# A change to a kernel

A Trainium2 kernel in raw Bass for eight cores. Each change is traced through the code before it is run; then its result is given, and at the end why.

## The inputs

From the reference program:

~~~python
kernel_name = 'mk_macaron_d1_jaxref_1024_57edb3'
def setup_inputs(seed: int = 0):
    np.random.seed(seed)
    _w = jnp.asarray
    def _L0_attn_setup():
        import jax, jax.numpy as jnp
        import numpy as np
        MAX_DIST = 8
        GUIDANCE_WEIGHT = 0.4
        EPS_MAG = 1e-06
        EPS_COS = 1e-08
        EPS_WSUM = 1e-08
        key = jax.random.key(seed)
        k1, k2 = jax.random.split(key)
        embeddings = jax.random.normal(k1, (4, 2048, 1024), dtype=jnp.float32)
        guidance_trajectories = jax.random.normal(k2, (512, 1024), dtype=jnp.float32)
        return {'embeddings': embeddings, 'guidance_trajectories': guidance_trajectories}
    _L0_attn_in = _L0_attn_setup()
    def _L0_ffn_setup():
        import jax, jax.numpy as jnp
        import numpy as np
        EPS = 1e-08
        def _ternary_linear(x, w):
            alpha = jnp.mean(jnp.abs(w))
            w_t = jnp.sign(w) * (jnp.abs(w) > 0.5 * alpha).astype(w.dtype)
            w_q = w + jax.lax.stop_gradient(w_t - w)
            d = x.shape[-1]
            rms = jnp.sqrt(jnp.sum(x * x, axis=-1, keepdims=True)) / jnp.sqrt(jnp.asarray(d, x.dtype))
            x_norm = x / (rms + EPS)
            return jnp.einsum('bsd,fd->bsf', x_norm, w_q)
        key = jax.random.key(seed)
        k1, k2, k3 = jax.random.split(key, 3)
        d_model, d_ff = (1024, 4096)
        B, S = (4, 4096)
        x = jax.random.normal(k1, (B, S, d_model), dtype=jnp.float32)
        w_up = jax.random.normal(k2, (d_ff, d_model), dtype=jnp.float32) * 0.02
        w_down = jax.random.normal(k3, (d_model, d_ff), dtype=jnp.float32) * 0.02
        return {'x': x, 'w_up': w_up, 'w_down': w_down}
    _L0_ffn_in = _L0_ffn_setup()
    _d = {
        "L0_attn_embeddings": _L0_attn_in["embeddings"],
        "L0_attn_guidance_trajectories": _L0_attn_in["guidance_trajectories"],
        "L0_ffn_w_up": _L0_ffn_in["w_up"],
        "L0_ffn_w_down": _L0_ffn_in["w_down"],
    }
    _x0 = _d["L0_attn_embeddings"]
    _d["L0_attn_embeddings"] = jax.random.normal(jax.random.fold_in(jax.random.key(seed), 1), (8, 4096, 1024), dtype=_x0.dtype)
    del _x0
    return _d
~~~

## The kernel

This version passes the check below. Parts that the changes do not touch are left out, as marked.

~~~python
import numpy as np
import concourse.bass as bass
import concourse.mybir as mybir
from concourse.bass_utils import run_bass_kernel_spmd
F32 = mybir.dt.float32
BF16 = mybir.dt.bfloat16
FP8 = mybir.dt.float8e4
AF = mybir.ActivationFunctionType
ALU = mybir.AluOpType
AX = mybir.AxisListType
S, D, G, F = 4096, 1024, 512, 4096
NCORE = 8
B = 256
DT, FT, GT = D // 128, F // 128, G // 128
NP = FT // 2
NQ = DT // 2
def wait(e, sem, value):
    if value > 0:
        e.wait_ge(sem, value)
def build(T=S):
    NB = T // B
    nc = bass.Bass("TRN2", target_bir_lowering=False)
    x_hbm = nc.dram_tensor("xT", [D, T], F32, kind="ExternalInput").ap()
    out_hbm = nc.dram_tensor("out", [D, T], F32, kind="ExternalOutput").ap()
    guid_hbm = nc.dram_tensor("guid", [G, D], F32, kind="ExternalInput").ap()
    guidT_hbm = nc.dram_tensor("guidT", [D, G], F32, kind="ExternalInput").ap()
    wup_hbm = nc.dram_tensor("wupP", [8 * 128, 4096], F32, kind="ExternalInput").ap()
    wdn_hbm = nc.dram_tensor("wdnP", [8 * 128, 4096], F32, kind="ExternalInput").ap()
    x_blk = x_hbm.rearrange("(t p) n -> p t n", p=128)
    out_blk = out_hbm.rearrange("(t p) n -> p t n", p=128)
    ARENA = 212544
    base, _ = nc.bump_sbuf(ARENA)
    off = [0]
    offs = {}
    def sb(name, cols, dtype, at=None):
        nbytes = cols * mybir.dt.size(dtype)
        if at is None:
            off[0] = (off[0] + 31) // 32 * 32
            at = off[0]
            off[0] += nbytes
        offs[name] = at
        return nc.alloc_sbuf_tensor_at(name, [128, cols], dtype, offset=base + at).ap()
    def tiles(ap, n):
        return ap.rearrange("p (t n) -> p t n", t=n)
    w8u = tiles(sb("w8u", DT * F, FP8), DT)
    w8d = tiles(sb("w8d", FT * D, FP8), DT)
    gsTf = sb("gsT", DT * G, F32)
    gsT = tiles(gsTf, DT)
    gd = tiles(sb("gd", GT * D, F32), GT)
    xn_h = sb("xn_h", DT * B, BF16)
    xn_l = sb("xn_l", DT * B, BF16)
    g_h = tiles(sb("g_h", FT * B, BF16), FT)
    g_l = tiles(sb("g_l", FT * B, BF16), FT)
    X = [sb(f"X{i}", DT * B, F32) for i in range(2)]
    cb = sb("cb", DT * B, F32)
    sq = sb("sq", DT * B, F32)
    dl = sb("dl", DT * B, F32)
    QTf = sb("QT", GT * B, F32, at=offs["dl"])
    QT = tiles(QTf, GT)
    YW = B + 8
    lnf = sb("ln", DT * YW, F32)
    ln = tiles(lnf, DT)
    P = [sb(f"P{i}", G, F32) for i in range(2)]
    gsq = sb("gsq", DT * G, F32, at=offs["gd"])
    tern = sb("tern", 4096, FP8, at=offs["P0"])
    junk = tiles(sb("junk", 8 * 512, BF16, at=offs["ln"]), 8)
    acc = sb("acc", 2 * B, F32)
    sA = sb("sA", B, F32)
    sB = sb("sB", B, F32)
    g32 = [sb(f"g32_{i}", 2 * B, F32) for i in range(2)]
    fA = sb("fA", B, F32)
    fB = sb("fB", B, F32)
    sS = sb("sS", B, F32)
    mg = sb("mg", B, F32)
    t2w = sb("t2w", YW, F32)
# ... lines 76 to 92 left out
    cols = {n: sb(n, 2, F32) for n in ("mgc", "t2c", "imc", "anc", "rc", "mx", "nb", "sm", "be")}
    assert off[0] <= ARENA, f"SBUF over budget: {off[0]}"
    UP_AT = [offs["g_h"], offs["g_l"], offs["gsT"], offs["gd"], offs["X0"], offs["sq"],
             offs["w8d"], offs["w8d"] + 16384]
    assert offs["X1"] == offs["X0"] + 8192 and offs["dl"] == offs["sq"] + 8192
    up = [sb(f"up{i}", 4096, F32, at=at) for i, at in enumerate(UP_AT)]
    dn = [sb(f"dn{i}", 4096, F32, at=UP_AT[2 + i]) for i in range(4)]
    SUMS = [4, 5, 0, 6, 1, 7, 2, 3]
    bank = [nc.alloc_psum_tensor(f"bank{i}", [128, 512], F32).ap() for i in range(8)]
    M, O, ST, SIM, IB = bank[0:2], bank[2:4], bank[4], bank[5:7], bank[7]
    NC = 135
    INF = [IB, SIM[0], SIM[1], IB]
    FIRST = 29
    def sem(name):
        return nc.alloc_semaphore(name)
    s_const, s_band = sem("constants_made"), sem("bands_masked")
    s_wu = [sem(f"wup_piece_{i}") for i in range(8)]
    s_wd = [sem(f"wdn_piece_{i}") for i in range(8)]
    s_wr = {i: sem(f"wdn_piece_again_{i}") for i in range(4, 8)}
    s_guid, s_guidT = sem("guid_loaded"), sem("guidT_loaded")
    s_cb, s_res = sem("x_loaded_for_norm"), [sem(f"x_loaded_residual_{i}") for i in range(2)]
    s_out = [sem(f"out_stored_{i}") for i in range(2)]
    s_ramp, s_abs, s_absd = sem("ramps_scaled"), sem("wup_abs_sums"), sem("wdn_abs_sums")
    s_absh = sem("wup_last_abs_sums")
    s_th, s_thp, s_tu, s_td = sem("threshold_steps"), sem("threshold_spread"), sem("wup_ternary"), sem("wdn_ternary")
    s_gsq, s_gt, s_gn, s_grt, s_gi, s_gs = (sem("guid_squares"), sem("guid_square_tree"), sem("guid_norms_pe"),
                                           sem("guid_norm_root"), sem("guid_inverse"), sem("guid_scaled"))
    s_mm1, s_mm2, s_ssq = sem("first_matmul_pair"), sem("second_matmul_pair"), sem("gelu_square_sums")
    s_gelu, s_gsqr, s_rt = sem("gelu_pair"), sem("gelu_squared_pair"), sem("gelu_rms_root")
    s_hi, s_lo, s_acc = sem("gelu_high_pair"), sem("gelu_low_pair"), sem("gelu_square_added")
    s_sc, s_evm, s_x = sem("out_scale_steps"), sem("out_scaled_pair"), sem("residual_added_pair")
    s_xn, s_xh, s_xl = sem("rows_normalised"), sem("rows_high"), sem("rows_low")
    s_t1, s_m1, s_c1, s_q1, s_u1, s_v1, s_r1, s_a1 = (
        sem("n1_row_tree"), sem("n1_mean_pe"), sem("n1_centred"), sem("n1_squared"), sem("n1_square_tree"),
        sem("n1_var_pe"), sem("n1_roots"), sem("n1_scale_steps"))
    s_t2, s_m2, s_c2, s_q2, s_u2, s_v2, s_r2, s_a2 = (
        sem("n2_row_tree"), sem("n2_mean_pe"), sem("n2_centred"), sem("n2_squared"), sem("n2_square_tree"),
        sem("n2_var_pe"), sem("n2_roots"), sem("n2_scale_steps"))
    s_ta, s_ma, s_ca, s_qa, s_ua, s_va, s_ra, s_aa = (
        sem("na_row_tree"), sem("na_mean_pe"), sem("na_centred"), sem("na_squared"), sem("na_square_tree"),
        sem("na_var_pe"), sem("na_root"), sem("na_scale"))
    s_ln, s_lnc, s_dl, s_dq, s_ud, s_mag = (sem("ln_rows"), sem("ln_carried"), sem("steps_taken"),
                                           sem("steps_squared"), sem("step_square_tree"), sem("magnitudes_pe"))
    s_mr, s_th2 = sem("magnitude_roots"), sem("magnitude_tanh")
    s_tk = sem("tanh_carried")
    s_al, s_cc, s_y, s_yc, s_u, s_iw = (sem("alpha_steps"), sem("column_steps"), sem("weighted_steps"),
                                        sem("weighted_carried"), sem("window_sums"), sem("weight_sums"))
    s_sim, s_mx, s_nb, s_exp, s_rs, s_be, s_bd = (sem("sims_tile"), sem("sims_max"), sem("sims_bias"), sem("exp_tile"),
                                                  sem("exp_inverse"), sem("beta"), sem("band_scaled"))
    s_qt, s_qe, s_qf, s_inf, s_ie, s_iv = (sem("q_tile"), sem("q_evacuated"), sem("q_carried"), sem("influence_pair"),
                                          sem("influence_steps"), sem("attention_added"))
    def f1(b):
        return 0 if b == 0 else 2 * b - 1
    def f2(b):
        return 2 * b + 2 if b < NB - 1 else 2 * NB - 1
    def pairs(x):
        return x.rearrange("p (t n) -> p t n", t=2)
    def wide(x, n):
        return x.unsqueeze(1).to_broadcast([128, n, B])
    def sync_prog(e):
        def rows(w, g):
            return w[g * 128:(g + 1) * 128, :]
# ... lines 155 to 168 left out
        e.wait_ge(s_td, 6)
        e.dma_start(out=tiles(X[0], DT), in_=x_blk[:, :, 0:B]).then_inc(s_res[0], 16)
        for g in (6, 7):
            e.wait_ge(s_td, 2 * (g - 2) + 2)
            e.dma_start(out=dn[g - 6], in_=rows(wdn_hbm, g)).then_inc(s_wr[g], 16)
        e.wait_ge(s_td, 14)
        e.dma_start(out=gsT, in_=guidT_hbm.rearrange("(t p) g -> p t g", p=128)).then_inc(s_guidT, 16)
        e.wait_ge(s_td, 16)
        e.wait_ge(s_gs, 1)
        e.dma_start(out=gd, in_=guid_hbm.rearrange("(t p) d -> p t d", p=128)).then_inc(s_guid, 16)
        for i in range(0, NB):
            if i + 1 < NB:
                b = i + 1
                if b >= 2:
                    e.wait_ge(s_out[b % 2], 16 * (b // 2))
                e.dma_start(out=tiles(X[b % 2], DT),
                            in_=x_blk[:, :, b * B:(b + 1) * B]).then_inc(s_res[b % 2], 16)
            if i + 2 < NB:
                b = i + 2
                e.wait_ge(s_xl, f1(b - 1) + 1)
                e.dma_start(out=tiles(cb, DT), in_=x_blk[:, :, b * B:(b + 1) * B]).then_inc(s_cb, 16)
            if i >= 0:
                e.wait_ge(s_x, 4 * f2(i) + 4)
                e.dma_start(out=out_blk[:, :, i * B:(i + 1) * B], in_=tiles(X[i % 2], DT)).then_inc(s_out[i % 2], 16)
        for k in range(2):
            e.wait_ge(s_out[k], 16 * ((NB + 1 - k) // 2))
    def gpsimd_prog(e):
        e.memset(ones, 1.0 / D).then_inc(s_const, 1)
        e.memset(eps5, 1e-5).then_inc(s_const, 1)
        e.memset(tiny, 1e-30).then_inc(s_const, 1)
        e.iota(bandC, pattern=[[-1, 128]], base=7, channel_multiplier=1,
               allow_small_or_imprecise_dtypes=True).then_inc(s_const, 1)
        e.iota(bandP, pattern=[[-1, 8]], base=-121, channel_multiplier=1,
               allow_small_or_imprecise_dtypes=True).then_inc(s_const, 1)
        e.iota(j8, pattern=[[0, 8]], base=-1, channel_multiplier=1,
               allow_small_or_imprecise_dtypes=True).then_inc(s_const, 1)
        e.iota(s8, pattern=[[1, 8]], base=-1, channel_multiplier=0,
               allow_small_or_imprecise_dtypes=True).then_inc(s_const, 1)
        e.wait_ge(s_ramp, 3)
        e.affine_select(out=bandC, in_=bandC, pattern=[[-1, 128]], compare_op=ALU.is_ge, fill=0.0,
# ... lines 209 to 224 left out
    def vector_prog(e):
# ... lines 226 to 247 left out
        def threshold(k, n):
            e.tensor_reduce(thr[:, 0:1], wsum[:, 64 * k:64 * k + 64], AX.X, ALU.add).then_inc(s_th, 1)
            e.wait_ge(s_thp, k + 1)
            e.tensor_scalar_mul(thr[:, 1:2], ST[:, 0:1], 0.5 * D / float(F * D)).then_inc(s_th, 1)
            e.wait_ge(s_th, n + 2)
            e.tensor_scalar_mul(thr[:, 2:3], thr[:, 1:2], -1.0).then_inc(s_th, 1)
            e.wait_ge(s_th, n + 3)
        def ternary(g, src, dst, done):
            if g:
                e.wait_ge(done, 2 * g)
            e.tensor_scalar(tern, src, thr[:, 2:3], None, ALU.is_lt, saturate=False).then_inc(done, 1)
            e.wait_ge(done, 2 * g + 1)
            n_t = dst.shape[1]
            e.scalar_tensor_tensor(dst, tiles(src, n_t), thr[:, 1:2], tiles(tern, n_t),
                                   ALU.is_gt, ALU.subtract, saturate=False).then_inc(done, 1)
        def ternary_up(g):
            ternary(g, up[g], w8u[:, :, g * 512:(g + 1) * 512], s_tu)
        def ternary_down(t):
            if t == 0:
                e.wait_ge(s_tu, 16)
            if t >= 4:
                e.wait_ge(s_wr[t], 16)
            ternary(t, dn[t if t < 4 else t % 2], w8d[:, t:t + 1, :], s_td)
        def abs_sum(g):
            n = 4 if g == 7 else 8
            e.wait_ge(s_wu[g], 16)
            e.tensor_reduce(wsum[:, 8 * g:8 * g + n], tiles(up[g][:, 0:512 * n], n), AX.X, ALU.add,
                            apply_absolute_value=True).then_inc(s_abs, 1)
        def tree(dst, src, done, n):
            e.tensor_add(dst[:, 0:4 * B], src[:, 0:4 * B], src[:, 4 * B:8 * B]).then_inc(done, 1)
            e.wait_ge(done, n + 1)
            e.tensor_add(dst[:, 0:2 * B], dst[:, 0:2 * B], dst[:, 2 * B:4 * B]).then_inc(done, 1)
            e.wait_ge(done, n + 2)
            e.tensor_add(dst[:, 0:B], dst[:, 0:B], dst[:, B:2 * B]).then_inc(done, 1)
        def scale_rows(c, scale, s_scale, v):
            e.wait_ge(s_scale, v)
            e.tensor_mul(tiles(c, DT), tiles(c, DT), wide(scale, DT)).then_inc(s_xn, 1)
        def split_rows(f, c):
            e.wait_ge(s_xn, f + 1)
            wait(e, s_mm1, 16 * f)
            e.tensor_copy(xn_h, c).then_inc(s_xh, 1)
            e.wait_ge(s_xh, f + 1)
            e.tensor_sub(xn_l, c, xn_h).then_inc(s_xl, 1)
        def rms_scale(a, b, s_root, s_a, n):
            e.wait_ge(s_root, n + 2)
            e.scalar_tensor_tensor(a, b, 1e-8, a, ALU.mult, ALU.add).then_inc(s_a, 1)
            e.wait_ge(s_a, n + 1)
            e.reciprocal(a, a).then_inc(s_a, 1)
        def ffn_pair(f, p):
            k = 16 * f + p
            g = g32[p % 2]
            e.wait_ge(s_gelu, k + 1)
            gh = g_h[:, 2 * p:2 * p + 2, :]
            gl = g_l[:, 2 * p:2 * p + 2, :]
            e.wait_ge(s_hi, k + 1)
            e.tensor_sub(gl, pairs(g), gh).then_inc(s_lo, 1)
            e.wait_ge(s_gsqr, k + 1)
            if p == 0:
                wait(e, s_ssq, f)
                e.tensor_copy(acc, g).then_inc(s_acc, 1)
            else:
                e.wait_ge(s_acc, k)
                e.tensor_add(acc, acc, g).then_inc(s_acc, 1)
        def ffn_scale(f):
            e.wait_ge(s_rt, f + 1)
            wait(e, s_x, 4 * f)
            e.tensor_scalar_add(sS, sS, 2e-8).then_inc(s_sc, 1)
            e.wait_ge(s_sc, 2 * f + 1)
            e.reciprocal(sS, sS).then_inc(s_sc, 1)
        def ffn_out(f, q, x, res):
            e.wait_ge(s_mm2, 4 * f + q + 1)
            if q == 0:
                e.wait_ge(s_sc, 2 * f + 2)
                if res is not None:
                    e.wait_ge(*res)
            o = O[q % 2]
            e.tensor_mul(pairs(o), pairs(o), wide(sS, 2)).then_inc(s_evm, 1)
            e.wait_ge(s_evm, 4 * f + q + 1)
            xs = x[:, 2 * q * B:(2 * q + 2) * B]
            e.tensor_add(xs, o, xs).then_inc(s_x, 1)
        def n1_mean(b):
            e.wait_ge(s_cb, 16 * (b + 1))
            if b >= 2:
                e.wait_ge(s_u, 8 * (b - 1))
            if b == 2:
                e.wait_ge(s_ie, FIRST)
            wait(e, s_v1, b)
            if b == 1:
                e.wait_ge(s_absd, 64)
            tree(lnf, cb, s_t1, 3 * b)
        def n1_centre(b):
            e.wait_ge(s_m1, b + 1)
            m = (SIM[0] if b >= 2 else ST)[:, 0:B]
            e.tensor_sub(tiles(cb, DT), tiles(cb, DT), wide(m, DT)).then_inc(s_c1, 1)
        def n1_var(b):
            e.wait_ge(s_q1, b + 1)
            tree(lnf, lnf, s_u1, 3 * b)
        def n1_scale(b):
            rms_scale(fA, fB, s_r1, s_a1, 2 * b)
            scale_rows(cb, fA, s_a1, 2 * b + 2)
        def n1_rows(b):
            split_rows(f1(b), cb)
        def n2_mean(b):
            e.wait_ge(s_iv, 4 * b + 4)
            tree(sq, X[b % 2], s_t2, 3 * b)
        def n2_centre(b):
            e.wait_ge(s_m2, b + 1)
            e.wait_ge(s_inf, 4 * b + 4)
            e.tensor_sub(tiles(dl, DT), tiles(X[b % 2], DT), wide(ST[:, 0:B], DT)).then_inc(s_c2, 1)
        def n2_var(b):
            e.wait_ge(s_q2, b + 1)
            tree(sq, sq, s_u2, 3 * b)
        def n2_rows(b):
            rms_scale(sA, sB, s_r2, s_a2, 2 * b)
            scale_rows(dl, sA, s_a2, 2 * b + 2)
            split_rows(f2(b), dl)
        def na_mean(b):
            e.wait_ge(s_x, 4 * f1(b) + 4)
            wait(e, s_v2, b)
            tree(sq, X[b % 2], s_ta, 3 * b)
        def na_centre(b):
            e.wait_ge(s_ma, b + 1)
            e.wait_ge(s_v1, min(b + 2, NB))
            e.tensor_sub(ln[:, :, 1:B + 1], tiles(X[b % 2], DT), wide(ST[:, 0:B], DT)).then_inc(s_ca, 1)
        def na_var(b):
            e.wait_ge(s_qa, b + 1)
            tree(sq, sq, s_ua, 3 * b)
        def na_scale(b):
            e.wait_ge(s_ra, b + 1)
            e.reciprocal(sB, sB).then_inc(s_aa, 1)
        def na_rows(b):
            e.wait_ge(s_aa, b + 1)
            e.tensor_mul(ln[:, :, 1:B + 1], ln[:, :, 1:B + 1], wide(sB, DT)).then_inc(s_ln, 1)
        def na_steps(b):
            e.wait_ge(s_ln, b + 1)
            before = lnc.unsqueeze(2) if b else ln[:, :, 1:2]
            e.tensor_copy(ln[:, :, 0:1], before).then_inc(s_lnc, 1)
            e.wait_ge(s_lnc, 2 * b + 1)
            e.tensor_copy(lnc.unsqueeze(2), ln[:, :, B:B + 1]).then_inc(s_lnc, 1)
            e.tensor_sub(tiles(dl, DT), ln[:, :, 1:B + 1], ln[:, :, 0:B]).then_inc(s_dl, 1)
        def na_mag(b):
            e.wait_ge(s_dq, b + 1)
            tree(sq, sq, s_ud, 3 * b)
        def at_alpha(b):
            e.wait_ge(s_mr, 2 * b + 1)
            e.reciprocal(al, mg).then_inc(s_al, 1)
            e.wait_ge(s_th2, 2 * b + 1)
            e.wait_ge(s_al, 3 * b + 1)
            e.tensor_mul(al, al, t2w[:, 7:B + 7]).then_inc(s_al, 1)
            e.wait_ge(s_al, 3 * b + 2)
            e.scalar_tensor_tensor(al, mg, 1e-6, al, ALU.is_gt, ALU.mult).then_inc(s_al, 1)
        def at_columns(b):
            c, n = cols, 6 * b
            e.wait_ge(s_mr, 2 * b + 2)
            e.reciprocal(c["imc"], c["mgc"]).then_inc(s_cc, 1)
            e.wait_ge(s_cc, n + 1)
            e.tensor_mul(c["anc"], c["mgc"], c["imc"]).then_inc(s_cc, 1)
            e.wait_ge(s_cc, n + 2)
            e.tensor_scalar(c["anc"], c["anc"], 1e-8, 0.5, ALU.max, ALU.mult).then_inc(s_cc, 1)
            e.wait_ge(s_cc, n + 3)
            e.reciprocal(c["anc"], c["anc"]).then_inc(s_cc, 1)
            e.wait_ge(s_cc, n + 4)
            e.tensor_mul(c["rc"], c["imc"], c["anc"]).then_inc(s_cc, 1)
            e.wait_ge(s_cc, n + 5)
            e.scalar_tensor_tensor(c["rc"], c["mgc"], 1e-6, c["rc"], ALU.is_gt, ALU.mult).then_inc(s_cc, 1)
        def at_max(b, k):
            t = 2 * b + k
            e.wait_ge(s_sim, t + 1)
            e.reduce_max(cols["mx"][:, k:k + 1], SIM[k], AX.X).then_inc(s_mx, 1)
            e.wait_ge(s_mx, t + 1)
            e.wait_ge(s_cc, 6 * b + 6)
            e.scalar_tensor_tensor(cols["nb"][:, k:k + 1], cols["rc"][:, k:k + 1], -1.0, cols["mx"][:, k:k + 1],
                                   ALU.mult, ALU.mult).then_inc(s_nb, 1)
        def at_beta(b, k):
            t = 2 * b + k
            sl = slice(k, k + 1)
            e.wait_ge(s_exp, t + 1)
            e.reciprocal(cols["sm"][:, sl], cols["sm"][:, sl]).then_inc(s_rs, 1)
            e.wait_ge(s_rs, t + 1)
            e.scalar_tensor_tensor(cols["be"][:, sl], cols["t2c"][:, sl], 0.4, cols["sm"][:, sl],
                                   ALU.mult, ALU.mult).then_inc(s_be, 1)
            e.wait_ge(s_be, t + 1)
            if t >= 2:
                e.wait_ge(s_qt, t - 1)
            e.tensor_scalar(bs[k], band0 if t == 0 else band, cols["be"][:, sl], None, ALU.mult).then_inc(s_bd, 1)
        def at_weighted(b):
            y = ln
            e.wait_ge(s_al, 3 * b + 3)
            e.tensor_mul(y[:, :, 7:B + 7], tiles(dl, DT), wide(al, DT)).then_inc(s_y, 1)
            if b:
                e.wait_ge(s_yc, 2 * b)
                e.tensor_copy(y[:, :, 0:7], tiles(yc, DT)).then_inc(s_yc, 1)
                e.wait_ge(s_tk, 2 * b)
                e.tensor_copy(t2w[:, 0:7], t2k).then_inc(s_tk, 1)
            else:
                e.memset(y[:, :, 0:7], 0.0).then_inc(s_yc, 1)
                e.memset(t2w[:, 0:7], 0.0).then_inc(s_tk, 1)
            e.wait_ge(s_y, b + 1)
            e.wait_ge(s_yc, 2 * b + 1)
            e.tensor_copy(tiles(yc, DT), y[:, :, B:B + 7]).then_inc(s_yc, 1)
        W = [0.1 + 0.9 * k / 7.0 for k in range(8)]
        def at_window(b, ks):
            y, u = ln, tiles(sq, DT)
            for k in ks:
                src = y[:, :, k:k + B]
                if k == 0:
                    e.wait_ge(s_yc, 2 * b + 2)
                    e.wait_ge(s_mag, b + 1)
                    e.tensor_scalar(u, src, 0.6 * W[0], None, ALU.mult).then_inc(s_u, 1)
                else:
                    e.wait_ge(s_u, 8 * b + k)
                    e.scalar_tensor_tensor(u, src, 0.6 * W[k], u, ALU.mult, ALU.add).then_inc(s_u, 1)
# ... lines 460 to 472 left out
        NW = 10
        def at_weights(b):
            n = b * NW + (29 if b else 0)
            e.wait_ge(s_th2, 2 * b + 1)
            e.wait_ge(s_tk, 2 * b + 1)
            e.tensor_copy(t2k, t2w[:, B:B + 7]).then_inc(s_tk, 1)
            for k in range(8):
                src = t2w[:, k:k + B]
                if k == 0:
                    e.wait_ge(s_yc, 2 * b + 2)
                    wait(e, s_iv, 4 * b)
                    e.tensor_scalar(iw, src, W[0], None, ALU.mult).then_inc(s_iw, 1)
                else:
                    e.wait_ge(s_iw, n)
                    e.scalar_tensor_tensor(iw, src, W[k], iw, ALU.mult, ALU.add).then_inc(s_iw, 1)
                n += 1
            if b == 0:
                e.wait_ge(s_iw, n)
                e.memset(iw[:, 0:8], 0.0).then_inc(s_iw, 1)
                n += 1
                for p in range(1, 8):
                    for j in range(1, p + 1):
                        c = 0.1 + 0.9 * (j - 1) / max(p - 1, 1)
                        e.wait_ge(s_iw, n)
                        e.scalar_tensor_tensor(iw[:, p:p + 1], t2w[:, 7 + j:8 + j], c, iw[:, p:p + 1],
                                               ALU.mult, ALU.add).then_inc(s_iw, 1)
                        n += 1
            e.wait_ge(s_iw, n)
            e.tensor_scalar_max(iw, iw, 1e-8).then_inc(s_iw, 1)
            e.wait_ge(s_iw, n + 1)
            e.reciprocal(iw, iw).then_inc(s_iw, 1)
        def iw_done(b):
            return (b + 1) * NW + 29
# ... lines 506 to 519 left out
        def at_out(b, q):
# ... lines 521 to 528 left out
            e.wait_ge(s_ie, n + 1)
            e.tensor_mul(tiles(sq[:, sl], 2), tiles(sq[:, sl], 2), wide(iw, 2)).then_inc(s_ie, 1)
            e.wait_ge(s_ie, n + 2)
            e.tensor_add(X[b % 2][:, sl], X[b % 2][:, sl], sq[:, sl]).then_inc(s_iv, 1)
        def guidance_norms():
            e.wait_ge(s_gsq, 1)
            e.tensor_add(gsq[:, 0:2048], gsq[:, 0:2048], gsq[:, 2048:4096]).then_inc(s_gt, 1)
            e.wait_ge(s_gt, 1)
            e.tensor_add(gsq[:, 0:1024], gsq[:, 0:1024], gsq[:, 1024:2048]).then_inc(s_gt, 1)
            e.wait_ge(s_gt, 2)
            e.tensor_add(gsq[:, 0:512], gsq[:, 0:512], gsq[:, 512:1024]).then_inc(s_gt, 1)
        def guidance_scale():
            e.wait_ge(s_grt, 1)
            e.tensor_scalar_max(gsq[:, 512:1024], gsq[:, 512:1024], 1e-8).then_inc(s_gi, 1)
            e.wait_ge(s_gi, 1)
            e.reciprocal(gsq[:, 512:1024], gsq[:, 512:1024]).then_inc(s_gi, 1)
            e.wait_ge(s_gi, 2)
            e.tensor_mul(gsT, gsT, gsq[:, 512:1024].unsqueeze(1).to_broadcast([128, DT, G])).then_inc(s_gs, 1)
# ... lines 547 to 557 left out
        e.wait_ge(s_absh, 4)
        threshold(0, 0)
        ternary_up(0)
        for g in range(1, 8):
            ternary_up(g)
            for p in (2 * g - 2, 2 * g - 1):
                if g == 1 and p == 0:
                    e.wait_ge(s_tu, 4)
                ffn_pair(0, p)
        ffn_pair(0, 14)
        ffn_pair(0, 15)
        e.wait_ge(s_absd, 64)
        threshold(1, 3)
        ternary_down(0)
        ternary_down(1)
        ternary_down(2)
        ffn_scale(0)
        ternary_down(3)
        ffn_out(0, 0, X[0], (s_res[0], 16))
        n1_mean(1)
        ternary_down(4)
        ternary_down(5)
        n1_centre(1)
        ffn_out(0, 1, X[0], None)
        ternary_down(6)
        ternary_down(7)
        n1_var(1)
        ffn_out(0, 2, X[0], None)
        n1_scale(1)
        ffn_out(0, 3, X[0], None)
        na_mean(0)
        n1_rows(1)
        guidance_norms()
        na_centre(0)
        na_var(0)
        guidance_scale()
        na_scale(0)
        na_rows(0)
        na_steps(0)
        na_mag(0)
        at_columns(0)
        at_alpha(0)
        at_weighted(0)
        at_max(0, 0)
        at_window(0, (0, 1, 2, 3))
        at_beta(0, 0)
        at_max(0, 1)
# ... lines 605 to 609 left out
        for i in range(NB):
            nx, n1 = i + 1 < NB, i + 2 < NB
            f = f1(i + 1)
            for p in range(NP):
                if nx:
                    ffn_pair(f, p)
                if i >= 0:
                    if p == 2:
                        q_carry(i)
                    if p in (5, 7, 9, 11):
                        at_out(i, (p - 5) // 2)
                    if p == 13:
                        n2_mean(i)
            b = i + 1
            if n1:
                n1_mean(i + 2)
            if i >= 0:
                n2_centre(i)
            if nx:
                ffn_scale(f)
            if i >= 0:
                n2_var(i)
            if nx:
                ffn_out(f, 0, X[b % 2], (s_res[b % 2], 16 * (b // 2 + 1)))
            if n1:
                n1_centre(i + 2)
            if i >= 0:
                n2_rows(i)
            if nx:
                ffn_out(f, 1, X[b % 2], None)
            if n1:
                n1_var(i + 2)
            if nx:
                ffn_out(f, 2, X[b % 2], None)
            if n1:
                n1_scale(i + 2)
            if nx:
                ffn_out(f, 3, X[b % 2], None)
            f = f2(i)
            for p in range(NP):
                if i >= 0:
                    ffn_pair(f, p)
                if nx:
                    if p == 0:
                        na_mean(i + 1)
                    if p == 4:
                        na_centre(i + 1)
                    if p == 7:
                        na_var(i + 1)
                    if p == 11:
                        na_scale(i + 1)
                    if p == 12:
                        na_rows(i + 1)
                    if p == 13:
                        na_steps(i + 1)
            if nx:
                na_mag(i + 1)
            if n1:
                n1_rows(i + 2)
            if i >= 0:
                ffn_scale(f)
                ffn_out(f, 0, X[i % 2], None)
            if nx:
                at_columns(i + 1)
                at_alpha(i + 1)
                at_weighted(i + 1)
                at_max(i + 1, 0)
                at_window(i + 1, (0, 1))
            if i >= 0:
                ffn_out(f, 1, X[i % 2], None)
            if nx:
                at_window(i + 1, (2, 3))
                at_beta(i + 1, 0)
                at_max(i + 1, 1)
                at_window(i + 1, (4, 5))
            if i >= 0:
                ffn_out(f, 2, X[i % 2], None)
            if nx:
                at_beta(i + 1, 1)
                at_window(i + 1, (6, 7))
                at_weights(i + 1)
            if i >= 0:
                ffn_out(f, 3, X[i % 2], None)
    def scalar_prog(e):
        def square(dst, src, done):
            e.activation(dst, src, AF.Square).then_inc(done, 1)
        def roots(psum, s_pe, v, a, b, done):
            e.wait_ge(s_pe, v)
            e.activation(a, psum, AF.Sqrt, bias=tiny).then_inc(done, 1)
            e.activation(b, psum, AF.Sqrt, bias=eps5).then_inc(done, 1)
        def n1_square(b):
            e.wait_ge(s_c1, b + 1)
            square(lnf[:, 0:DT * B], cb, s_q1)
        def n1_roots(b):
            if b:
                e.wait_ge(s_a1, 2 * b)
                e.wait_ge(s_xn, f1(b - 1) + 1)
            roots((SIM[1] if b >= 2 else ST)[:, 0:B], s_v1, b + 1, fA, fB, s_r1)
        def ffn_pair(f, p):
            k = 16 * f + p
            e.wait_ge(s_mm1, k + 1)
            wait(e, s_acc, k - 1)
            e.activation(g32[p % 2], M[p % 2], AF.Gelu).then_inc(s_gelu, 1)
            wait(e, s_mm2, 4 * f)
            if f == 0 and p == 0:
                e.wait_ge(s_tu, 2)
            e.activation(g_h[:, 2 * p:2 * p + 2, :], pairs(M[p % 2]), AF.Gelu).then_inc(s_hi, 1)
            e.wait_ge(s_gelu, k + 1)
            e.wait_ge(s_lo, k + 1)
            square(g32[p % 2], g32[p % 2], s_gsqr)
        def ffn_root(f):
            e.wait_ge(s_ssq, f + 1)
            wait(e, s_evm, 4 * f)
            e.activation(sS, IB[:, 0:B], AF.Sqrt, bias=tiny).then_inc(s_rt, 1)
        def abs_sum(n):
            g = SUMS[n]
            e.wait_ge(s_wd[g], 16)
            for h in range(8):
                if n:
                    e.wait_ge(s_absd, 8 * n + h - 7)
                e.activation(junk[:, h, :], dn[g % 4][:, 512 * h:512 * h + 512], AF.Abs,
                             accum_out=wsum[:, 64 + 8 * n + h:65 + 8 * n + h]).then_inc(s_absd, 1)
        e.wait_ge(s_const, 7)
        n1_square(0)
        n1_roots(0)
        e.wait_ge(s_wu[7], 16)
        e.wait_ge(s_v1, 1)
        for h in range(4, 8):
            e.activation(junk[:, h, :], up[7][:, 512 * h:512 * h + 512], AF.Abs,
                         accum_out=wsum[:, 56 + h:57 + h]).then_inc(s_absh, 1)
# ... lines 740 to 762 left out
        for i in range(-1, NB):
            nx, n1 = i + 1 < NB, i + 2 < NB
            f = f1(i + 1)
            if i >= 0:
                for p in range(NP):
                    if nx:
                        ffn_pair(f, p)
                    if p == 2:
# ... lines 771 to 773 left out
                        e.copy(tiles(QT[:, 3, :], 2), tiles(ST[:, 0:2 * NC], 2)[:, :, 0:128]).then_inc(s_qe, 2)
                if nx:
                    ffn_root(f)
                if i >= 0:
                    e.wait_ge(s_c2, i + 1)
                    square(sq, dl, s_q2)
                    if i >= 1:
                        e.wait_ge(s_xn, f2(i - 1) + 1)
                    e.wait_ge(s_ln, i + 1)
                    roots(ST[:, 0:B], s_v2, i + 1, sA, sB, s_r2)
                if n1:
                    n1_square(i + 2)
                    n1_roots(i + 2)
            f = f2(i)
            for p in range(NP):
                if i >= 0:
                    ffn_pair(f, p)
                if nx:
                    b = i + 1
                    if p == 6:
                        e.wait_ge(s_ca, b + 1)
                        e.activation(tiles(sq, DT), ln[:, :, 1:B + 1], AF.Square).then_inc(s_qa, 1)
                    if p == 10:
                        e.wait_ge(s_va, b + 1)
                        wait(e, s_a2, 2 * b)
                        e.activation(sB, ST[:, 0:B], AF.Sqrt, bias=eps5).then_inc(s_ra, 1)
            if nx:
                e.wait_ge(s_dl, i + 2)
                square(sq, dl, s_dq)
            if i >= 0:
                ffn_root(f)
            if nx:
                b = i + 1
                e.wait_ge(s_mag, b + 1)
                wait(e, s_al, 3 * b)
                e.activation(mg, ST[:, 0:B], AF.Sqrt, bias=tiny, scale=float(D)).then_inc(s_mr, 1)
                wait(e, s_nb, 2 * b)
                e.activation(cols["mgc"], ST[:, B:B + 2], AF.Sqrt, bias=tiny, scale=float(D)).then_inc(s_mr, 1)
                e.wait_ge(s_mr, 2 * b + 2)
                if b:
                    e.wait_ge(s_iw, iw_kept(b))
                e.activation(t2w[:, 7:B + 7], mg, AF.Tanh, scale=2.0).then_inc(s_th2, 1)
                wait(e, s_be, 2 * b)
                e.activation(cols["t2c"], cols["mgc"], AF.Tanh, scale=2.0).then_inc(s_th2, 1)
                for k in range(2):
                    t = 2 * b + k
                    e.wait_ge(s_nb, t + 1)
                    e.wait_ge(s_sim, t + 1)
                    wait(e, s_qt, t - 1)
                    e.activation(P[k], SIM[k], AF.Exp, scale=cols["rc"][:, k:k + 1], bias=cols["nb"][:, k:k + 1],
                                 accum_out=cols["sm"][:, k:k + 1]).then_inc(s_exp, 1)
    def iw_kept(b):
        return b * 10 + 29
    def tensor_prog(e):
        def spread(out, src, done):
            e.matmul(out, ones, src, start=True, stop=True).then_inc(done, 1)
        e.wait_ge(s_const, 1)
        def n1_mean(b):
            e.wait_ge(s_t1, 3 * b + 3)
            if b >= 2:
                e.wait_ge(s_ie, FIRST + 8 * (b - 2) + 3)
            else:
                wait(e, s_r1, 2 * b)
                if b:
                    e.wait_ge(s_th, 6)
            spread((SIM[0] if b >= 2 else ST)[:, 0:B], lnf[:, 0:B], s_m1)
        def n1_var(b):
            e.wait_ge(s_u1, 3 * b + 3)
            if b >= 2:
                e.wait_ge(s_ie, FIRST + 8 * (b - 2) + 5)
            spread((SIM[1] if b >= 2 else ST)[:, 0:B], lnf[:, 0:B], s_v1)
        def ffn_pair(f, p):
            k = 16 * f + p
            if p == 0:
                e.wait_ge(s_xl, f + 1)
            wait(e, s_hi, k - 1)
            for h in range(2):
                ft = 2 * p + h
                out = M[p % 2][:, h * B:(h + 1) * B]
                for t in range(DT):
                    w = w8u[:, t, ft * 128:(ft + 1) * 128]
                    e.matmul(out, w, xn_h[:, t * B:(t + 1) * B], start=(t == 0), stop=False)
                    inst = e.matmul(out, w, xn_l[:, t * B:(t + 1) * B], start=False, stop=(t == DT - 1))
            inst.then_inc(s_mm1, 1)
        def ffn_quarter(f, q, halves=(0, 1)):
            if halves[0] == 0:
                wait(e, s_x, 4 * f + q - 1)
            for h in halves:
                t = 2 * q + h
                if f == 0:
                    e.wait_ge(s_td, 2 * t + 2)
                out = O[q % 2][:, h * B:(h + 1) * B]
                for ft in range(FT):
                    if q == 0 and h == 0:
                        if ft == 0:
                            e.wait_ge(s_lo, 16 * f + 12)
                        elif ft >= 24 and ft % 2 == 0:
                            e.wait_ge(s_lo, 16 * f + ft // 2 + 1)
                    w = w8d[:, t, ft * 128:(ft + 1) * 128]
                    e.matmul(out, w, g_h[:, ft, :], start=(ft == 0), stop=False)
                    inst = e.matmul(out, w, g_l[:, ft, :], start=False, stop=(ft == FT - 1))
                if q == 0 and h == 0:
                    e.wait_ge(s_acc, 16 * f + 16)
                    if f:
                        e.wait_ge(s_rt, f)
                    if f % 2:
                        e.wait_ge(s_ie, FIRST + 8 * (f // 2) + 7)
                    e.matmul(IB[:, 0:B], ones, acc[:, 0:B], start=True, stop=False)
                    e.matmul(IB[:, 0:B], ones, acc[:, B:2 * B], start=False, stop=True).then_inc(s_ssq, 1)
            if halves[-1] == 1:
                inst.then_inc(s_mm2, 1)
        def sims(b, k):
            e.wait_ge(s_dl, b + 1)
            if b == 0:
                e.wait_ge(s_gs, 1)
            if b:
                e.wait_ge(s_ie, FIRST + 8 * (b - 1) + 5)
            if b + 1 < NB:
                if b >= 1:
                    e.wait_ge(s_c1, b + 2)
                    e.wait_ge(s_r1, 2 * b + 4)
            for t in range(DT):
                inst = e.matmul(SIM[k], dl[:, t * B + k * 128:t * B + k * 128 + 128], gsT[:, t, :],
                                start=(t == 0), stop=(t == DT - 1))
            inst.then_inc(s_sim, 1)
        def q_tile(b, k):
            e.wait_ge(s_bd, 2 * b + k + 1)
            e.wait_ge(s_exp, 2 * b + k + 1)
            if k == 0:
                e.wait_ge(s_mr, 2 * b + 2)
                wait(e, s_qf, 3 * b)
            for gt in range(GT):
                out = SIM[k][:, gt * NC:(gt + 1) * NC] if gt < 3 else ST[:, k * NC:(k + 1) * NC]
                inst = e.matmul(out, P[k][:, gt * 128:(gt + 1) * 128], bs[k][:, 0:NC], start=True, stop=True)
            inst.then_inc(s_qt, 1)
        def influence(b, q):
            if q == 0:
# ... lines 911 to 915 left out
            for h in range(2):
                t = 2 * q + h
                for gt in range(GT):
                    inst = e.matmul(INF[q][:, h * B:(h + 1) * B], gd[:, gt, t * 128:(t + 1) * 128], QT[:, gt, :],
                                    start=(gt == 0), stop=(gt == GT - 1))
            inst.then_inc(s_inf, 1)
        n1_mean(0)
        n1_var(0)
# ... lines 924 to 938 left out
        def guidance_norms():
            e.wait_ge(s_gt, 3)
            e.wait_ge(s_rt, 1)
            spread(IB, gsq[:, 0:512], s_gn)
        for i in range(-1, NB):
            nx, n1 = i + 1 < NB, i + 2 < NB
            f = f1(i + 1)
            if i >= 0:
                for p in range(NP):
                    if nx:
                        ffn_pair(f, p)
                    if i >= 0:
# ... lines 951 to 953 left out
                        if p in (4, 6, 8, 10):
                            influence(i, (p - 4) // 2)
                if nx:
                    ffn_quarter(f, 0, (0,))
                if i >= 0:
                    e.wait_ge(s_t2, 3 * i + 3)
                    e.wait_ge(s_qf, 3 * i + 3)
                    spread(ST[:, 0:B], sq[:, 0:B], s_m2)
                if nx:
                    ffn_quarter(f, 0, (1,))
                if n1:
                    n1_mean(i + 2)
                if nx:
                    ffn_quarter(f, 1, (0,))
                if i >= 0:
                    e.wait_ge(s_u2, 3 * i + 3)
                    e.wait_ge(s_c2, i + 1)
                    spread(ST[:, 0:B], sq[:, 0:B], s_v2)
                if nx:
                    ffn_quarter(f, 1, (1,))
                    ffn_quarter(f, 2)
                if n1:
                    n1_var(i + 2)
                if nx:
                    ffn_quarter(f, 3)
            f = f2(i)
            for p in range(NP):
                if i >= 0:
                    ffn_pair(f, p)
                if nx:
                    b = i + 1
                    if p == 3:
                        e.wait_ge(s_ta, 3 * b + 3)
                        wait(e, s_r2, 2 * b)
                        if b < 2:
                            e.wait_ge(s_r1, 2 * min(b + 2, NB))
# ... lines 990 to 996 left out
            if i >= 0:
                ffn_quarter(f, 0)
            if nx:
                b = i + 1
                e.wait_ge(s_ud, 3 * b + 3)
# ... lines 1002 to 1007 left out
            if i >= 0:
                ffn_quarter(f, 1)
            if nx:
                sims(i + 1, 1)
            if i >= 0:
# ... lines 1013 to 1021 left out
def kernel(L0_attn_embeddings, L0_attn_guidance_trajectories, L0_ffn_w_up,
# ... lines 1023 to 1032 left out
    in_maps = [{"xT": np.ascontiguousarray(x[b].T), **shared} for b in range(NCORE)]
    res = run_bass_kernel_spmd(nc, in_maps, core_ids=list(range(NCORE)))
    return np.stack([np.ascontiguousarray(res.results[b]["out"].T) for b in range(NCORE)], axis=0)
~~~

## The check

Each version is built for the chip and then run in the instruction-level simulator with its race detector on. The run must end, and the outputs must be finite and agree with the reference within bounds. A version can fail by a data race, a semaphore race, a deadlock, NaN or inf, wrong values, a read of memory that it has not written, or a refusal by the build. The simulator fills memory that was never written with NaN and refuses most reads of bytes that still belong to an earlier tile.

## Change 1, to the kernel above

~~~diff
--- before.py
+++ after.py
@@ -51,6 +51,8 @@
     xn_l = sb("xn_l", DT * B, BF16)
     g_h = tiles(sb("g_h", FT * B, BF16), FT)
     g_l = tiles(sb("g_l", FT * B, BF16), FT)
+    assert offs["g_l"] == offs["g_h"] + 2 * FT * B
+    g_hl = sb("g_hl", 2 * FT * B, BF16, at=offs["g_h"]).rearrange("p (s t n) -> p s t n", s=2, t=FT)
     X = [sb(f"X{i}", DT * B, F32) for i in range(2)]
     cb = sb("cb", DT * B, F32)
     sq = sb("sq", DT * B, F32)
@@ -117,10 +119,10 @@
     s_th, s_thp, s_tu, s_td = sem("threshold_steps"), sem("threshold_spread"), sem("wup_ternary"), sem("wdn_ternary")
     s_gsq, s_gt, s_gn, s_grt, s_gi, s_gs = (sem("guid_squares"), sem("guid_square_tree"), sem("guid_norms_pe"),
                                            sem("guid_norm_root"), sem("guid_inverse"), sem("guid_scaled"))
-    s_mm1, s_mm2, s_ssq = sem("first_matmul_pair"), sem("second_matmul_pair"), sem("gelu_square_sums")
+    s_mm1, s_mm2, s_ssq = sem("first_matmul_pair"), sem("second_matmul_tile"), sem("gelu_square_sums")
     s_gelu, s_gsqr, s_rt = sem("gelu_pair"), sem("gelu_squared_pair"), sem("gelu_rms_root")
     s_hi, s_lo, s_acc = sem("gelu_high_pair"), sem("gelu_low_pair"), sem("gelu_square_added")
-    s_sc, s_evm, s_x = sem("out_scale_steps"), sem("out_scaled_pair"), sem("residual_added_pair")
+    s_sc, s_evm, s_x = sem("out_scale_steps"), sem("out_scaled_tile"), sem("residual_parts_added")
     s_xn, s_xh, s_xl = sem("rows_normalised"), sem("rows_high"), sem("rows_low")
     s_t1, s_m1, s_c1, s_q1, s_u1, s_v1, s_r1, s_a1 = (
         sem("n1_row_tree"), sem("n1_mean_pe"), sem("n1_centred"), sem("n1_squared"), sem("n1_square_tree"),
@@ -188,7 +190,7 @@
                 e.wait_ge(s_xl, f1(b - 1) + 1)
                 e.dma_start(out=tiles(cb, DT), in_=x_blk[:, :, b * B:(b + 1) * B]).then_inc(s_cb, 16)
             if i >= 0:
-                e.wait_ge(s_x, 4 * f2(i) + 4)
+                e.wait_ge(s_x, 16 * f2(i) + 16)
                 e.dma_start(out=out_blk[:, :, i * B:(i + 1) * B], in_=tiles(X[i % 2], DT)).then_inc(s_out[i % 2], 16)
         for k in range(2):
             e.wait_ge(s_out[k], 16 * ((NB + 1 - k) // 2))
@@ -303,28 +305,31 @@
             e.tensor_sub(gl, pairs(g), gh).then_inc(s_lo, 1)
             e.wait_ge(s_gsqr, k + 1)
             if p == 0:
-                wait(e, s_ssq, f)
+                wait(e, s_x, 16 * f)
                 e.tensor_copy(acc, g).then_inc(s_acc, 1)
             else:
                 e.wait_ge(s_acc, k)
                 e.tensor_add(acc, acc, g).then_inc(s_acc, 1)
         def ffn_scale(f):
             e.wait_ge(s_rt, f + 1)
-            wait(e, s_x, 4 * f)
+            wait(e, s_x, 16 * f)
             e.tensor_scalar_add(sS, sS, 2e-8).then_inc(s_sc, 1)
             e.wait_ge(s_sc, 2 * f + 1)
             e.reciprocal(sS, sS).then_inc(s_sc, 1)
-        def ffn_out(f, q, x, res):
-            e.wait_ge(s_mm2, 4 * f + q + 1)
-            if q == 0:
+        def ffn_out(f, t, x, res):
+            n = 16 * f + 2 * t
+            e.wait_ge(s_mm2, 8 * f + t + 1)
+            wait(e, s_x, n)
+            if t == 0:
                 e.wait_ge(s_sc, 2 * f + 2)
                 if res is not None:
                     e.wait_ge(*res)
-            o = O[q % 2]
-            e.tensor_mul(pairs(o), pairs(o), wide(sS, 2)).then_inc(s_evm, 1)
-            e.wait_ge(s_evm, 4 * f + q + 1)
-            xs = x[:, 2 * q * B:(2 * q + 2) * B]
-            e.tensor_add(xs, o, xs).then_inc(s_x, 1)
+            e.tensor_mul(pairs(acc), pairs(O[t % 2]), wide(sS, 2)).then_inc(s_evm, 1)
+            xs = x[:, t * B:(t + 1) * B]
+            e.wait_ge(s_evm, 8 * f + t + 1)
+            e.tensor_add(xs, xs, acc[:, 0:B]).then_inc(s_x, 1)
+            e.wait_ge(s_x, n + 1)
+            e.tensor_add(xs, xs, acc[:, B:2 * B]).then_inc(s_x, 1)
         def n1_mean(b):
             e.wait_ge(s_cb, 16 * (b + 1))
             if b >= 2:
@@ -362,7 +367,7 @@
             scale_rows(dl, sA, s_a2, 2 * b + 2)
             split_rows(f2(b), dl)
         def na_mean(b):
-            e.wait_ge(s_x, 4 * f1(b) + 4)
+            e.wait_ge(s_x, 16 * f1(b) + 16)
             wait(e, s_v2, b)
             tree(sq, X[b % 2], s_ta, 3 * b)
         def na_centre(b):
@@ -572,19 +577,23 @@
         ternary_down(1)
         ternary_down(2)
         ffn_scale(0)
+        ffn_out(0, 0, X[0], (s_res[0], 16))
         ternary_down(3)
-        ffn_out(0, 0, X[0], (s_res[0], 16))
+        ffn_out(0, 1, X[0], None)
         n1_mean(1)
         ternary_down(4)
+        ffn_out(0, 2, X[0], None)
         ternary_down(5)
         n1_centre(1)
-        ffn_out(0, 1, X[0], None)
+        ffn_out(0, 3, X[0], None)
         ternary_down(6)
+        ffn_out(0, 4, X[0], None)
         ternary_down(7)
         n1_var(1)
-        ffn_out(0, 2, X[0], None)
+        ffn_out(0, 5, X[0], None)
         n1_scale(1)
-        ffn_out(0, 3, X[0], None)
+        ffn_out(0, 6, X[0], None)
+        ffn_out(0, 7, X[0], None)
         na_mean(0)
         n1_rows(1)
         guidance_norms()
@@ -627,24 +636,29 @@
                 n2_centre(i)
             if nx:
                 ffn_scale(f)
+                ffn_out(f, 0, X[b % 2], (s_res[b % 2], 16 * (b // 2 + 1)))
             if i >= 0:
                 n2_var(i)
             if nx:
-                ffn_out(f, 0, X[b % 2], (s_res[b % 2], 16 * (b // 2 + 1)))
+                ffn_out(f, 1, X[b % 2], None)
             if n1:
                 n1_centre(i + 2)
+            if nx:
+                ffn_out(f, 2, X[b % 2], None)
             if i >= 0:
                 n2_rows(i)
             if nx:
-                ffn_out(f, 1, X[b % 2], None)
+                ffn_out(f, 3, X[b % 2], None)
             if n1:
                 n1_var(i + 2)
             if nx:
-                ffn_out(f, 2, X[b % 2], None)
+                ffn_out(f, 4, X[b % 2], None)
+                ffn_out(f, 5, X[b % 2], None)
             if n1:
                 n1_scale(i + 2)
             if nx:
-                ffn_out(f, 3, X[b % 2], None)
+                ffn_out(f, 6, X[b % 2], None)
+                ffn_out(f, 7, X[b % 2], None)
             f = f2(i)
             for p in range(NP):
                 if i >= 0:
@@ -669,27 +683,37 @@
             if i >= 0:
                 ffn_scale(f)
                 ffn_out(f, 0, X[i % 2], None)
+                ffn_out(f, 1, X[i % 2], None)
             if nx:
                 at_columns(i + 1)
                 at_alpha(i + 1)
+            if i >= 0:
+                ffn_out(f, 2, X[i % 2], None)
+            if nx:
                 at_weighted(i + 1)
                 at_max(i + 1, 0)
                 at_window(i + 1, (0, 1))
             if i >= 0:
-                ffn_out(f, 1, X[i % 2], None)
+                ffn_out(f, 3, X[i % 2], None)
             if nx:
                 at_window(i + 1, (2, 3))
                 at_beta(i + 1, 0)
+            if i >= 0:
+                ffn_out(f, 4, X[i % 2], None)
+            if nx:
                 at_max(i + 1, 1)
                 at_window(i + 1, (4, 5))
             if i >= 0:
-                ffn_out(f, 2, X[i % 2], None)
+                ffn_out(f, 5, X[i % 2], None)
             if nx:
                 at_beta(i + 1, 1)
                 at_window(i + 1, (6, 7))
+            if i >= 0:
+                ffn_out(f, 6, X[i % 2], None)
+            if nx:
                 at_weights(i + 1)
             if i >= 0:
-                ffn_out(f, 3, X[i % 2], None)
+                ffn_out(f, 7, X[i % 2], None)
     def scalar_prog(e):
         def square(dst, src, done):
             e.activation(dst, src, AF.Square).then_inc(done, 1)
@@ -710,7 +734,7 @@
             e.wait_ge(s_mm1, k + 1)
             wait(e, s_acc, k - 1)
             e.activation(g32[p % 2], M[p % 2], AF.Gelu).then_inc(s_gelu, 1)
-            wait(e, s_mm2, 4 * f)
+            wait(e, s_mm2, 8 * f)
             if f == 0 and p == 0:
                 e.wait_ge(s_tu, 2)
             e.activation(g_h[:, 2 * p:2 * p + 2, :], pairs(M[p % 2]), AF.Gelu).then_inc(s_hi, 1)
@@ -719,7 +743,7 @@
             square(g32[p % 2], g32[p % 2], s_gsqr)
         def ffn_root(f):
             e.wait_ge(s_ssq, f + 1)
-            wait(e, s_evm, 4 * f)
+            wait(e, s_evm, 8 * f)
             e.activation(sS, IB[:, 0:B], AF.Sqrt, bias=tiny).then_inc(s_rt, 1)
         def abs_sum(n):
             g = SUMS[n]
@@ -856,13 +880,11 @@
                     inst = e.matmul(out, w, xn_l[:, t * B:(t + 1) * B], start=False, stop=(t == DT - 1))
             inst.then_inc(s_mm1, 1)
         def ffn_quarter(f, q, halves=(0, 1)):
-            if halves[0] == 0:
-                wait(e, s_x, 4 * f + q - 1)
             for h in halves:
                 t = 2 * q + h
+                wait(e, s_evm, 8 * f + t - 1)
                 if f == 0:
                     e.wait_ge(s_td, 2 * t + 2)
-                out = O[q % 2][:, h * B:(h + 1) * B]
                 for ft in range(FT):
                     if q == 0 and h == 0:
                         if ft == 0:
@@ -870,8 +892,8 @@
                         elif ft >= 24 and ft % 2 == 0:
                             e.wait_ge(s_lo, 16 * f + ft // 2 + 1)
                     w = w8d[:, t, ft * 128:(ft + 1) * 128]
-                    e.matmul(out, w, g_h[:, ft, :], start=(ft == 0), stop=False)
-                    inst = e.matmul(out, w, g_l[:, ft, :], start=False, stop=(ft == FT - 1))
+                    inst = e.matmul(pairs(O[t % 2]), w, g_hl[:, :, ft, :], start=(ft == 0), stop=(ft == FT - 1))
+                inst.then_inc(s_mm2, 1)
                 if q == 0 and h == 0:
                     e.wait_ge(s_acc, 16 * f + 16)
                     if f:
@@ -880,8 +902,6 @@
                         e.wait_ge(s_ie, FIRST + 8 * (f // 2) + 7)
                     e.matmul(IB[:, 0:B], ones, acc[:, 0:B], start=True, stop=False)
                     e.matmul(IB[:, 0:B], ones, acc[:, B:2 * B], start=False, stop=True).then_inc(s_ssq, 1)
-            if halves[-1] == 1:
-                inst.then_inc(s_mm2, 1)
         def sims(b, k):
             e.wait_ge(s_dl, b + 1)
             if b == 0:
~~~

### Trace

1. The diff, in order.
 - `g_hl`: a second name over `g_h` and `g_l`, seen as [128, 2, 32, 256] bf16, with an assert on the offsets.
 - Names of `s_mm2`, `s_evm`, `s_x` change; per ffn they now count 8, 8 and 16 instead of 4, 4, 4.
 - sync: the output DMA waits `s_x` at `16 * f2(i) + 16`.
 - DVE `ffn_pair`: at p == 0 the wait on `s_ssq` becomes `s_x` at 16f.
 - DVE `ffn_scale`, `ffn_out`: per tile t, one multiply PSUM O[t%2] → `acc`, then two adds into X.
 - `na_mean`: `s_x` at `16 * f1(b) + 16`.
 - DVE prologue and both halves of the loop: eight `ffn_out` calls at new places.
 - ScalarE: `s_mm2` at 8f, `s_evm` at 8f.
 - PE `ffn_quarter`: the `s_x` wait becomes `s_evm` at 8f+t-1 per tile; one 512-column matmul per ft; `s_mm2` per tile.

2. The alias. `g_h` takes 32·256·2 = 16384 bytes, a multiple of 32, so `g_l` starts 16384 later and `2 * FT * B` = 16384 satisfies the assert. Element [s, t, n] sits at s·8192 + t·256 + n elements: s=0 is `g_h`, s=1 is `g_l`. No arena bytes are added. The bytes read through `g_hl` are written under other names: ScalarE writes `g_h` (`s_hi`), DVE writes `g_l` (`s_lo`, after waiting `s_hi`). PE waits `s_lo` at 16f+12 for ft 0..23, then at ft 24 16f+13, and at ft 30 16f+16. Pair p covers ft 2p and 2p+1, so both halves exist before the first read.

3. Is the new matmul legal? Moving operand [128, 2, 256], 512 columns; output `pairs(O[t % 2])`, 512 fp32 = 2 KiB, exactly one bank. The Trainium skill's TensorE page gives 128×512 as the moving limit, and its PSUM page lets one matmul fill one bank. The s step is 8192 elements, inside a 16-bit step; partitions come from dim 0. Weights stay fp8 128×128 as in the old pair of matmuls. `start` at ft 0 clears the bits of the whole bank; only one group lives in the bank, and 31 later matmuls accumulate. The high products land in columns 0..255, the low ones in 256..511.

4. Is O reused too early? Tile t needs the multiply of tile t-2 finished; that is increment 8f+t-1 of `s_evm`. f=0: t=0,1 give -1 and 0, skipped, and the banks are fresh; t=2 waits 1. f=1: t=0 waits 7 (tile 6 of f=0), t=1 waits 8. Last f=31, t=7: 254 = 248+6, tile 5's multiply. The adds read only `acc` and `xs`, so waiting on `s_evm` instead of `s_x` suffices, and PE and DVE are kept out of one bank together.

5. The reuse of `acc`. The multiply of tile 0 overwrites bytes that PE reads for `s_ssq`. It waits `s_sc` at 2f+2, behind `s_rt` f+1, behind `s_ssq` f+1, so both PE reads are done. The last `acc` sum is ordered too, since PE waits `s_acc` 16f+16. Tile t's multiply waits `s_x` ≥ 16f+2t, so both adds of tile t-1 have read `acc`. The first add waits `s_evm` 8f+t+1, the second `s_x` n+1, which orders the read-modify-write of `xs`.
 - Does dropping `s_ssq` at p == 0 lose an order? For f=1 `s_x` ≥ 16 means all of `ffn_out(0, *)` ran, itself behind `s_ssq` 1. It covers the old wait and also the last read of `acc`.

6. Operands of the new DVE instructions: the multiply has one PSUM tensor input, and `sS` broadcast from SBUF; the output is fp32 SBUF. The adds use SBUF only. The result is x + sS·high + sS·low, the old sum up to fp32 rounding.

7. Other counters. ScalarE overwrites `g_h` after `s_mm2` 8f, all eight tiles of f-1; DVE's `g_l` write follows `s_hi`. `ffn_root` overwrites `sS` after `s_evm` 8f, all its readers. `na_mean` and the output DMA wait for sixteen adds of their f. The order f1(1)=1, f2(0)=2, f1(2)=3, f2(1)=4 up to f2(15)=31 is kept by the DVE loop, so counts rise in order.

8. Can the finer PE waits make a cycle? First half, i=0, f=1. PE: tile 0, ssq, m2 spread, tile 1, n1_mean, tile 2 (needs out 0), v2 spread (needs n2_var), tile 3 (out 1), tile 4 (out 2), tile 5 (out 3), n1_var, tile 6 (out 4), tile 7 (out 5). DVE: n2_centre (m2), scale, out 0, n2_var, out 1 (tile 1), n1_centre (PE n1_mean, before tile 2), out 2 (tile 2), n2_rows (v2, after tile 2), out 3, n1_var, out 4, out 5 (tile 5 needs out 3), n1_scale (PE n1_var follows tile 5), out 6, out 7. Each needs only earlier work.
 - With i = 14 the n1 calls vanish, which only removes waits; i = 15 has no f1 ffn.

9. Second half. Out 0 and 1 come before `at_columns`, so tiles 2 and 3 (waits 8f+1, 8f+2) are released. `at_columns` needs `s_mag`; its PE spread is in lines not printed, after `s_ud`, which `na_mag` supplies before `ffn_scale`. Out 2 and 3 need tiles 2 and 3. `sims(i+1, 1)` is printed after quarter 1 and needs no later output. `at_beta(…, 0)` precedes out 4 and `at_beta(…, 1)` precedes out 6, so q tiles placed around quarters 2 and 3 would have their inputs. The exact tail of PE is left out.

10. Prologue. Out (0, 0) moved before `ternary_down(3)`: it needs `s_res[0]` 16, whose DMA waits `s_td` 6, reached by `ternary_down(2)`. X0 shares bytes with dn[2], whose last reader is that same step. Tile 0 needs `s_td` 2, and out 0 needs tile 0. Tile 3 needs `s_td` 8 and `s_evm` 2; DVE gives `ternary_down(3)`, then out 1. Tile 4: 10 and 3, from `ternary_down(4)` then out 2. Tile 5: 12 and 4, from `ternary_down(5)` and out 3, with `n1_centre(1)` between them.
 - That wants PE's `n1_mean(1)` before tile 5. PE's prologue lines are left out; the loop places it before quarter 1. Tiles 6 and 7 want 14/5 and 16/6, given by `ternary_down(6)` then out 4 and `ternary_down(7)` then out 5, all before `n1_scale(1)`.

11. Did PE lose an order that the old `s_x` wait gave to other banks? In the first half old quarter 2 implied out of quarter 0; new tile 4 implies out 2, later in DVE's program and past n1_centre. Tile 6 implies out 4, past n1_var. In the second half tile 6 implies out 4, past `at_beta(…, 0)`. The new waits reach further along DVE, and X is never a PE operand.

12. Weighing. Every printed wait closes. The riskiest new access is the multiply into `acc`, closed by `wait(e, s_x, n)` and the `s_sc` wait at t == 0. What remains is the unprinted PE prologue order. The forecast is that the version passes.

Verdict before the run: it passes the check (chance of passing: 86 in 100).

### Result

The version read memory that it had not written, or went out of bounds.

~~~text
RuntimeError: Attempt to read data for sbuf tensor g_hl_51 (id: 14) accessed memory that's potentially conflicting with
  - g_h_49 (line 42, 
~~~

## Trying a fix

The message, cut after "line 42,", refuses a read through `g_hl_51` (id 14) because its bytes potentially conflict with `g_h_49`; line 42 is given for `g_h_49`. Change 1 allocates `g_hl` at `offs["g_h"]` as a third tensor. ScalarE writes the high halves as `g_h`, DVE the low halves as `g_l`, and nothing ever writes `g_hl`. The first matmul in `ffn_quarter` then reads `g_hl[:, :, ft, :]`, bytes that belong to the other tensors. Semaphores cannot cure that. One allocation has to own all 32768 bytes, with `g_h` and `g_l` as slices of it, so writers and reader share one tensor. Restoring two matmuls would undo the change. `UP_AT` still needs both offsets. No other printed alias added by the change has this slip.

~~~diff
--- before.py
+++ after.py
@@ -50,8 +50,7 @@
     xn_h = sb("xn_h", DT * B, BF16)
     xn_l = sb("xn_l", DT * B, BF16)
-    g_h = tiles(sb("g_h", FT * B, BF16), FT)
-    g_l = tiles(sb("g_l", FT * B, BF16), FT)
-    assert offs["g_l"] == offs["g_h"] + 2 * FT * B
-    g_hl = sb("g_hl", 2 * FT * B, BF16, at=offs["g_h"]).rearrange("p (s t n) -> p s t n", s=2, t=FT)
+    g_hl = sb("g_hl", 2 * FT * B, BF16).rearrange("p (s t n) -> p s t n", s=2, t=FT)
+    g_h, g_l = g_hl[:, 0, :, :], g_hl[:, 1, :, :]
+    offs["g_h"], offs["g_l"] = offs["g_hl"], offs["g_hl"] + 2 * FT * B
     X = [sb(f"X{i}", DT * B, F32) for i in range(2)]
     cb = sb("cb", DT * B, F32)
~~~

All three names now address one tensor at the same offsets, so the wide matmul reads what `s_hi` and `s_lo` already order. The arena total stays the same and `UP_AT` keeps its addresses. New risk: `up[1]` is still read while the high half, now in the same tensor, is written; the bytes are disjoint, so a check by bytes accepts it. The refused read may also have hidden a deadlock in the unprinted PE order. Both risks look smaller than the cure. Chance of passing: 85 in 100.

The patched version passed the check.

The pass confirms that the ownership of the `g_hl` bytes was the fault and that the prologue order closes. The patch only quiets the check: addresses, waits and instructions are as before, and nothing is given up; the patched version was not run on a chip.

## Why change 1 failed

The rule that decides comes from the check's text: most reads of bytes that still belong to an earlier tile are refused. Before the change each half was read under the name that its producer wrote, `g_h[:, ft, :]` and `g_l[:, ft, :]`. By the code only the checker objects: the bytes were written, and the `s_lo` waits precede the reads, `s_lo` itself following `s_hi`. The chip was not run.

The trace in hindsight. Step 2 went wrong. It stated the fact that mattered, "The bytes read through `g_hl` are written under other names", then closed it with semaphores: "both halves exist before the first read". It took equal addresses and a completed write as enough.

The passing code shows the safe pattern. `QT` is placed over `dl` with `at=offs["dl"]`, yet the printed `e.copy(tiles(QT[:, 3, :], 2), ...)` writes under the name `QT`. `tern` over `P0` is written by `tensor_scalar(tern, ...)` before it is read. `tiles(X[0], DT)` is a view of the single allocation `X0`.

Step 12 consequently named the multiply into `acc` as the riskiest access; the new read through `g_hl` was. Its "What remains is the unprinted PE prologue order" was false as well: the ownership of the bytes read through `g_hl` also remained, and those lines are printed. The counts in steps 4 and 5 hold on recount, and the patched version passes with those waits unchanged.

To carry over. When a change adds a second allocation over existing bytes with `at=`, look for a write under that new name before its first read. If the producers write only under the old names, this checker refuses most such reads however well they are ordered; views of one allocation avoid that.
